# Attention weights of the first layer's edge pass: a second copy in PSUM, sharing the constants' bank, for scaling the values

A Trainium2 kernel in raw Bass, reviewed for correctness before it was run.

## The reference

~~~python
import numpy as np
import jax
import jax.numpy as jnp
def _softmax(x, axis=-1):
    return jax.nn.softmax(x, axis=axis)
def _gelu(x):
    return jax.nn.gelu(x, approximate=True)
def _silu(x):
    return jax.nn.silu(x)
def _sigmoid(x):
    return jax.nn.sigmoid(x)
def _layernorm(x, axis=-1, eps=1e-05):
    m = jnp.mean(x, axis=axis, keepdims=True)
    v = jnp.var(x, axis=axis, keepdims=True)
    return (x - m) / jnp.sqrt(v + eps)
def _scatter_add(tgt, idx, src, axis=0):
    return tgt.at[idx].add(src)
def _segment_sum(src, seg, n):
    return jax.ops.segment_sum(src, seg, n)
kernel_name = 'mk_gnn_resnorm_d2_gnn_r8_0d7f06'
def setup_inputs(seed: int=0):
    np.random.seed(seed)
    _w = jnp.asarray
    def _rec_inputs():
        import jax
        import jax.numpy as jnp
        _gk = jax.random.key(seed)
        x = -0.000202 + 1 * jax.random.normal(jax.random.fold_in(_gk, 1), (12500, 128), jnp.float32)
        _s = jax.random.randint(jax.random.fold_in(_gk, 2), (100000,), 0, 12500, jnp.int32)
        _d = jax.random.randint(jax.random.fold_in(_gk, 3), (100000,), 0, 12500, jnp.int32)
        _loop = jnp.arange(12500, dtype=jnp.int32)
        src = jnp.concatenate([_s, _d, _loop])
        dst = jnp.concatenate([_d, _s, _loop])
        _o = jnp.argsort(dst, stable=True)
        src = src[_o]
        dst = dst[_o]
        edge_attr_128 = -4.21973e-05 + 0.999841 * jax.random.normal(jax.random.fold_in(_gk, 11), (212500, 128), jnp.float32)
        return (x, src, dst, edge_attr_128)
    x, src, dst, edge_attr_128 = _rec_inputs()
    def _L0_gnn_setup():
        import jax, jax.numpy as jnp
        import numpy as np
        NUM_HEADS = 8
        BN_EPS = 1e-05
        ATTN_EPS = 1e-06
        key = jax.random.key(seed)
        N, E, D = (6250, 75000, 128)
        ks = jax.random.split(key, 7)
        s = 1.0 / np.sqrt(D).astype(np.float32)
        return {'x': jax.random.normal(ks[0], (N, D), jnp.float32), 'edge_attr': jax.random.normal(ks[1], (E, D), jnp.float32), 'WQ': jax.random.normal(ks[2], (D, D), jnp.float32) * s, 'WK': jax.random.normal(ks[3], (D, D), jnp.float32) * s, 'WV': jax.random.normal(ks[4], (D, D), jnp.float32) * s, 'WE': jax.random.normal(ks[5], (D, D), jnp.float32) * s, 'bn_gamma': jnp.ones((D,), jnp.float32), 'bn_beta': jnp.zeros((D,), jnp.float32), 'edge_index': jax.random.randint(ks[6], (2, E), 0, N, dtype=jnp.int32)}
    _L0_gnn_all = _L0_gnn_setup()
    _L0_gnn_in = {k: v for k, v in _L0_gnn_all.items() if k in ('WQ', 'WK', 'WV', 'WE', 'bn_gamma', 'bn_beta')}
    del _L0_gnn_all
    def _L1_gnn_setup():
        import jax, jax.numpy as jnp
        import numpy as np
        NEG_SLOPE = 0.2
        BN_EPS = 1e-05
        SM_EPS = 1e-16
        def _bn_relu(h, gamma, beta):
            mu = h.mean(axis=0)
            var = ((h - mu) ** 2).mean(axis=0)
            return jax.nn.relu((h - mu) * jax.lax.rsqrt(var + BN_EPS) * gamma + beta)
        N, E, C = (6250, 100000, 128)
        key = jax.random.key(seed)
        ks = jax.random.split(key, 12)
        s = 1.0 / np.sqrt(C)
        return {'x': jax.random.normal(ks[0], (N, C), jnp.float32), 'edge_index': jax.random.randint(ks[1], (2, E), 0, N, jnp.int64), 'W': jax.random.uniform(ks[2], (C, C), jnp.float32, -s, s), 'att_src': jax.random.uniform(ks[3], (C,), jnp.float32, -s, s), 'att_dst': jax.random.uniform(ks[4], (C,), jnp.float32, -s, s), 'bias_gat': jnp.zeros((C,), jnp.float32), 'W1': jax.random.uniform(ks[5], (C, C), jnp.float32, -s, s), 'b1': jax.random.uniform(ks[6], (C,), jnp.float32, -s, s), 'g1': jnp.ones((C,), jnp.float32), 'be1': jnp.zeros((C,), jnp.float32), 'W2': jax.random.uniform(ks[7], (C, C), jnp.float32, -s, s), 'b2': jax.random.uniform(ks[8], (C,), jnp.float32, -s, s), 'g2': jnp.ones((C,), jnp.float32), 'be2': jnp.zeros((C,), jnp.float32)}
    _L1_gnn_all = _L1_gnn_setup()
    _L1_gnn_in = {k: v for k, v in _L1_gnn_all.items() if k in ('W', 'att_src', 'att_dst', 'bias_gat', 'W1', 'b1', 'g1', 'be1', 'W2', 'b2', 'g2', 'be2')}
    del _L1_gnn_all
    return {'x': x, 'src': src, 'dst': dst, 'edge_attr_128': edge_attr_128, 'L0_gnn_WQ': _L0_gnn_in['WQ'], 'L0_gnn_WK': _L0_gnn_in['WK'], 'L0_gnn_WV': _L0_gnn_in['WV'], 'L0_gnn_WE': _L0_gnn_in['WE'], 'L0_gnn_bn_gamma': _L0_gnn_in['bn_gamma'], 'L0_gnn_bn_beta': _L0_gnn_in['bn_beta'], 'L1_gnn_W': _L1_gnn_in['W'], 'L1_gnn_att_src': _L1_gnn_in['att_src'], 'L1_gnn_att_dst': _L1_gnn_in['att_dst'], 'L1_gnn_bias_gat': _L1_gnn_in['bias_gat'], 'L1_gnn_W1': _L1_gnn_in['W1'], 'L1_gnn_b1': _L1_gnn_in['b1'], 'L1_gnn_g1': _L1_gnn_in['g1'], 'L1_gnn_be1': _L1_gnn_in['be1'], 'L1_gnn_W2': _L1_gnn_in['W2'], 'L1_gnn_b2': _L1_gnn_in['b2'], 'L1_gnn_g2': _L1_gnn_in['g2'], 'L1_gnn_be2': _L1_gnn_in['be2']}
def reference(x, src, dst, edge_attr_128, L0_gnn_WQ, L0_gnn_WK, L0_gnn_WV, L0_gnn_WE, L0_gnn_bn_gamma, L0_gnn_bn_beta, L1_gnn_W, L1_gnn_att_src, L1_gnn_att_dst, L1_gnn_bias_gat, L1_gnn_W1, L1_gnn_b1, L1_gnn_g1, L1_gnn_be1, L1_gnn_W2, L1_gnn_b2, L1_gnn_g2, L1_gnn_be2):
    import jax
    import jax.numpy as jnp
    def _L0_gnn_ref(x, edge_attr, WQ, WK, WV, WE, bn_gamma, bn_beta, edge_index):
        import jax, jax.numpy as jnp
        import numpy as np
        NUM_HEADS = 8
        BN_EPS = 1e-05
        ATTN_EPS = 1e-06
        N, D = x.shape
        H = NUM_HEADS
        dh = D // H
        Q = (x @ WQ).reshape(N, H, dh)
        K = (x @ WK).reshape(N, H, dh)
        V = (x @ WV).reshape(N, H, dh)
        Eh = (edge_attr @ WE).reshape(-1, H, dh)
        src, dst = (edge_index[0], edge_index[1])
        score = K[src] * Q[dst] / jnp.sqrt(jnp.float32(dh)) * Eh
        score = jnp.exp(jnp.clip(score.sum(-1, keepdims=True), -5.0, 5.0))
        msg = V[src] * score
        wV = jax.ops.segment_sum(msg, dst, num_segments=N)
        Z = jax.ops.segment_sum(score, dst, num_segments=N)
        h_attn = (wV / (Z + ATTN_EPS)).reshape(N, D)
        h = x + h_attn
        mean = h.mean(axis=0)
        var = jnp.mean((h - mean) ** 2, axis=0)
        return (h - mean) * jax.lax.rsqrt(var + BN_EPS) * bn_gamma + bn_beta
    def _L1_gnn_ref(x, edge_index, W, att_src, att_dst, bias_gat, W1, b1, g1, be1, W2, b2, g2, be2):
        import jax, jax.numpy as jnp
        import numpy as np
        NEG_SLOPE = 0.2
        BN_EPS = 1e-05
        SM_EPS = 1e-16
        def _bn_relu(h, gamma, beta):
            mu = h.mean(axis=0)
            var = ((h - mu) ** 2).mean(axis=0)
            return jax.nn.relu((h - mu) * jax.lax.rsqrt(var + BN_EPS) * gamma + beta)
        N = x.shape[0]
        loops = jnp.arange(N, dtype=edge_index.dtype)
        src = jnp.concatenate([edge_index[0], loops])
        dst = jnp.concatenate([edge_index[1], loops])
        xl = x @ W
        a_src = xl @ att_src
        a_dst = xl @ att_dst
        e = jax.nn.leaky_relu(a_src[src] + a_dst[dst], NEG_SLOPE)
        m = jax.ops.segment_max(e, dst, num_segments=N)
        e = jnp.exp(e - m[dst])
        denom = jax.ops.segment_sum(e, dst, num_segments=N)
        alpha = e / (denom[dst] + SM_EPS)
        out = jax.ops.segment_sum(alpha[:, None] * xl[src], dst, num_segments=N) + bias_gat
        h = _bn_relu(out @ W1 + b1, g1, be1)
        h = _bn_relu(h @ W2 + b2, g2, be2)
        return h + x
    edge_index = jnp.stack([src, dst])
    x = _layernorm(x + _L0_gnn_ref(x, edge_attr_128, L0_gnn_WQ, L0_gnn_WK, L0_gnn_WV, L0_gnn_WE, L0_gnn_bn_gamma, L0_gnn_bn_beta, edge_index), axis=-1)
    x = _layernorm(x + _L1_gnn_ref(x, edge_index, L1_gnn_W, L1_gnn_att_src, L1_gnn_att_dst, L1_gnn_bias_gat, L1_gnn_W1, L1_gnn_b1, L1_gnn_g1, L1_gnn_be1, L1_gnn_W2, L1_gnn_b2, L1_gnn_g2, L1_gnn_be2), axis=-1)
    return x
_drawn_inputs = setup_inputs
def setup_inputs(seed=0):
    import zlib
    import numpy as np
    out = dict(_drawn_inputs(seed))
    spreads = {'L0_gnn_bn_gamma': (1.0, 0.2),
     'L0_gnn_bn_beta': (0.0, 0.1),
     'L1_gnn_bias_gat': (0.0, 0.8),
     'L1_gnn_g1': (1.0, 0.2),
     'L1_gnn_be1': (0.0, 0.279),
     'L1_gnn_g2': (1.0, 0.2),
     'L1_gnn_be2': (0.0, 0.1)}
    factors = {'L1_gnn_b1': 8.0, 'L1_gnn_b2': 8.0}
    for name, (base, spread) in spreads.items():
        noise = np.random.default_rng([zlib.crc32(name.encode()), seed]).standard_normal(out[name].shape)
        drawn = base * np.exp(spread * noise) if base else spread * noise
        out[name] = jnp.asarray(drawn.astype(out[name].dtype))
    for name, factor in factors.items():
        out[name] = (out[name] * factor).astype(out[name].dtype)
    return out
~~~

## The kernel before

This version passed the check below.

Parts that the change does not touch are left out, as marked.

~~~python
from contextlib import ExitStack
import concourse.bass as bass
from concourse import mybir
F32 = mybir.dt.float32
I32 = mybir.dt.int32
ALU = mybir.AluOpType
ACT = mybir.ActivationFunctionType
AX = mybir.AxisListType.X
P = 128
D = 128
H = 8
DH = D // H
N = 12500
E = 212500
G = 512
NG = -(-N // G)
NP = NG * G
T = G // P
NB = NP // P
CE = 512
K = CE // P
U, V = 8, 16
B = 8
STAGES = 3
NC = -(-(-(-E // CE)) // V) * V
CR = 104
CJ = NC // CR
W = 64
SG = N // NG
ROW1 = 132
LAST = E - (NC - 1) * CE
FAR_ROW = 32
SHIFTS = N // W + 1
FAR = 1.0e6
MASKED = -1.0e30
NORM_EPS = 1e-5
PIECES = ((0, 3), (3, 12), (12, NG))
DEN_PIECES = ((0, 2), (2, 9), (9, 17), (17, NG))
XK_PIECES = ((0, 2), (2, 6), (6, 11), (11, 18), (18, NG))
LEAD = 2
DMA_LEAD = 16
ATTN_EPS = 1e-6
SM_EPS = 1e-16
ROW0 = 2 * D + H
SLOPE = 0.2
CLIP = 5.0
# ... lines 47 to 61 left out
def counted(nc, ctx, m, name):
    m["used"].append(ctx.enter_context(nc.semaphore(name)))
# ... lines 64 to 117 left out
def build(nc, xt, xk, src_cols, dst_rows, dst_cols, edges, weights, vectors, out):
    with ExitStack() as ctx:
        def sb(name, shape, dt=F32):
            return ctx.enter_context(nc.sbuf_tensor(name, shape, dt))
        def dram(name, shape, dt=F32):
            return nc.dram_tensor(name, shape, dt, kind="Internal").ap()
# ... lines 124 to 132 left out
        m["inv_row1"] = dram("inv_row1", [NP])
        m["local_table"] = dram("local_table", [NC, CE])
        m["base_table"] = dram("base_table", [NC], I32)
        m["far_table"] = dram("far_table", [NC], I32)
# ... lines 137 to 145 left out
        m["passed"] = ctx.enter_context(nc.semaphore("passed"))
        m["rows_in"] = [ctx.enter_context(nc.semaphore(f"rows_in{i}")) for i in range(V)]
# ... lines 148 to 162 left out
def edges0(nc, m, xk, src_cols, dst_rows, dst_cols, edges, weights, vectors):
    with ExitStack() as ctx:
        sem = lambda name: counted(nc, ctx, m, name)
        sb = lambda name, shape, dt=F32: ctx.enter_context(nc.sbuf_tensor(name, shape, dt))
        ps = lambda name, shape: ctx.enter_context(nc.psum_tensor(name, shape, F32))
# ... lines 168 to 174 left out
        q_stored = [sem(f"q_stored{s}") for s in range(2)]
        rows = acc[0:CR, 0, 0:CJ * CE].rearrange("p (j e) -> p j e", e=CE)
        low = acc[0:CR, 0, CJ * CE:2 * CJ * CE].rearrange("p (j e) -> p j e", e=CE)
        rows_i = acc[0:CR, 0, 2 * CJ * CE:3 * CJ * CE].bitcast(I32).rearrange("p (j e) -> p j e", e=CE)
        cols_i = acc[:, 0, 3 * CJ * CE:3 * CJ * CE + NC * K].bitcast(I32).rearrange("p (c k) -> p c k", k=K)
        nodes_x = acc[:, 1, :].rearrange("p (g k q) -> p g k q", k=T, q=P)
        base_f = sb("base_f", [P, CJ])
        base_i = sb("base_i", [P, CJ], I32)
        far_f = sb("far_f", [P, CJ])
        far_i = sb("far_i", [P, CJ], I32)
        base_all_i = sb("base_all_i", [P, NC], I32)
        base_all = sb("base_all", [P, NC])
        far_row = sb("far_row", [P, NC + 1])
        kv_out = sb("kv_out", [P, STAGES, T, 2 * D])
        q_out = sb("q_out", [P, 2, T, D])
        kv_rows = m["kv_table"].rearrange("(g p k) d -> g p (k d)", k=T, p=P)
        q_rows = m["q_table"].rearrange("(g p k) d -> g p (k d)", k=T, p=P)
        src_in = [sem(f"src_in{i}") for i in range(2)]
        edge_in = [sem(f"edge_in{u}") for u in range(4)]
        window_in = [sem(f"window_in{u}") for u in range(4)]
        kv_in = m["rows_in"][0:U]
        local_in = [sem(f"local_in{u}") for u in range(4)]
        local_ready, local_stored, line_made = sem("local_ready"), sem("local_stored"), sem("line_made")
        hot_ready, hott_ready = sem("hot_ready"), sem("hott_ready")
        sums_out, turned = sem("sums_out"), sem("spread_and_turned")
        gated, scored = sem("gated"), sem("scored")
        weighed, valued, summed, added = sem("weighed"), sem("valued"), sem("summed"), sem("added")
        mult, clear = sem("mult"), sem("cleared")
        idx = sb("idx", [P, 2, B * K], I32)
        eat = sb("eat", [P, 4, CE])
        qw = sb("qw", [W, 4, D])
        local = sb("local", [W, 4, CE])
        line = sb("line", [P, 1])
        kv = sb("kv_g", [P, U, K, ROW0])
        hot = sb("hot", [P, 4, K, W])
        hott = sb("hott", [W, 2, CE])
        prod = sb("prod", [P, CE])
        score = sb("score", [P, 2, K * H])
        sums = sb("sums", [W, 2, D + H])
        ps_pair = ps("ps_pair", [P, 2, 2, CE])
        ps_eh = ps_pair[:, 0].rearrange("p b (k d) -> p b k d", d=D)
        ps_q = ps_pair[:, 1].rearrange("p b (k d) -> p b k d", d=D)
        ps_sum = ps("ps_sum", [P, 2, CE // 2])
        ps_turn = ps("ps_turn", [P, 2, CE])
        ps_iota = ps("ps_iota", [P, CE])[:, 0:W]
        regs = ctx.enter_context(ExitStack())
        block = ctx.enter_context(nc.Block())
        @block.sync
        def _(sp):
            sp.dma_start(rows_i, dst_rows.rearrange("(p j) e -> p j e", j=CJ)).then_inc(rows_in, 16)
            sp.dma_start(cols_i, dst_cols).then_inc(cols_in, 16)
            def load_src(first, i):
                sp.dma_start(idx[:, i], src_cols[:, bass.ds(first, B * K)]).then_inc(src_in[i], 16)
            def load_edges(c, u):
                sp.dma_start(eat[:, u % 4], edges[bass.ds(c, 1)].rearrange("a d e -> d (a e)")).then_inc(edge_in[u % 4], 16)
            bases = base_registers(sp, regs, V, "sp0_base")
            def load_window(u, j):
                base = known_base(nc, sp, bases[j])
                sp.dma_start(qw[:, u % 4], m["q_table"][bass.ds(base, W), :]).then_inc(window_in[u % 4], 16)
            def load_local(c, u):
                sp.dma_start(local[:, u % 4], m["local_table"][bass.ds(c, 1), :].partition_broadcast(W)).then_inc(local_in[u % 4], 16)
            load_src(0, 0)
            load_src(B * K, 1)
            sp.wait_ge(base_ready, 1)
            sp.dma_start(m["base_table"].rearrange("(p j) -> p j", j=CJ), base_i[0:CR, :]).then_inc(base_stored, 16)
            sp.dma_start(m["far_table"].rearrange("(p j) -> p j", j=CJ), far_i[0:CR, :]).then_inc(base_stored, 16)
            def store_kv(g):
                sp.wait_ge(taken, 2 * g + 2)
                sp.dma_start(kv_rows[g], kv_out[:, g % STAGES].rearrange("p k d -> p (k d)")).then_inc(kv_stored[g % STAGES], 16)
            sp.wait_ge(local_ready, 1)
            sp.dma_start(m["local_table"].rearrange("(p j) e -> p j e", j=CJ), low).then_inc(local_stored, 16)
            for g in range(6):
                store_kv(g)
            sp.wait_ge(base_stored, 32)
            sp.dma_start(m["base_row"][0:1, 0:NC], m["base_table"].unsqueeze(0)).then_inc(base_back, 16)
            sp.dma_start(m["base_row"][FAR_ROW:FAR_ROW + 1, 0:NC], m["far_table"].unsqueeze(0)).then_inc(base_back, 16)
            sp.dma_start(base_all_i[:], m["base_table"].partition_broadcast(P)).then_inc(base_back, 16)
            for g in range(6, NG):
                store_kv(g)
            sp.wait_ge(local_stored, 16)
            for u in range(4):
                load_local(u, u)
                load_edges(u, u)
            for g in range(NG):
# ... lines 259 to 279 left out
        def _(pool):
# ... lines 281 to 294 left out
            def gather(c, v, last=False):
# ... lines 296 to 299 left out
                for k in range(-(-LAST // P) if last else K):
                    nc.gpsimd.indirect_dma_start(
                        out=kv[:, u, k, 0:2 * D], out_offset=None, in_=m["kv_table"],
                        in_offset=bass.IndirectOffsetOnAxis(ap=idx[:, i, u * K + k:u * K + k + 1],
                                                            axis=0)).then_inc(kv_in[u], 16)
# ... lines 305 to 315 left out
        def _(pe):
# ... lines 317 to 349 left out
            def sum_up(c, u):
# ... lines 351 to 354 left out
                for k in range(K):
                    mm = nc.tensor.matmul(ps_sum[0:W, b, 0:D + H], hot[:, u % 4, k], kv[:, u, k, D:ROW0],
                                          start=(k == 0), stop=(k == K - 1))
                mm.then_inc(summed, 1)
# ... lines 359 to 361 left out
                pe.wait_ge(added, c - 1 + LEAD)
                nc.tensor.matmul(ps_turn[:, b, 0:W], sums[:, b, 0:D], m["ident"][0:W, 0:W], start=True, stop=True)
                nc.tensor.matmul(ps_turn[0:H, b, W:2 * W], sums[:, b, D:D + H], m["ident"][0:W, 0:W],
                                 start=True, stop=True).then_inc(turned, 1)
            spread_out(0, 0, True)
            spread_out(1, 1, True)
            def body(c, u, peeled):
                sum_up(c, u)
                if not (peeled and c + 2 >= NC):
                    spread_out(c + 2, (u + 2) % U)
                turn_sums(c, u)
            over_chunks(pe, body, NC, U)
        @block.scalar
        def _(act):
            act.dma_start(m["w"][:], weights).then_inc(weights_in, 16)
            for piece, (first, end) in enumerate(XK_PIECES):
                act.dma_start(acc[:, 1, first * G:end * G], xk[:, first * G:end * G]).then_inc(xk_in[piece], 16)
            act.dma_start(m["vec"][:], vectors).then_inc(weights_in, 16)
            lead(act, [sums_out], LEAD)
            for g in range(NG):
                if g >= STAGES:
                    act.wait_ge(kv_stored[g % STAGES], 16 * (g // STAGES))
                for half in range(2):
                    act.wait_ge(projected, 2 * g + half + 1)
                    nc.scalar.activation(kv_out[:, g % STAGES, 2 * half:2 * half + 2].rearrange("p k d -> p (k d)"),
                                         ps_pair[:, g % 2, half], ACT.Identity).then_inc(taken, 1)
            for g in range(NG):
                if g >= 2:
                    act.wait_ge(q_stored[g % 2], 16 * (g // 2))
                act.wait_ge(projected, 2 * NG + g + 1)
                nc.scalar.activation(q_out[:, g % 2].rearrange("p k d -> p (k d)"), ps_pair[:, 1 - g % 4 // 2, g % 2],
                                     ACT.Identity, scale=DH ** -0.5).then_inc(taken, 1)
            def keep_sums(c, u):
                b = u % 2
                act.wait_ge(summed, c + 1 + LEAD)
                act.wait_ge(turned, c - 1 + LEAD)
                nc.scalar.copy(sums[:, b], ps_sum[0:W, b, 0:D + H]).then_inc(sums_out, 1)
            def weigh(c, u):
                act.wait_ge(scored, c + 1)
                nc.scalar.activation(kv[:, u, :, 2 * D:ROW0], score[:, u % 2].rearrange("p (k h) -> p k h", h=H),
                                     ACT.Exp).then_inc(weighed, 1)
            weigh(0, 0)
            def body(c, u, peeled):
                keep_sums(c, u)
                if not (peeled and c + 1 >= NC):
                    weigh(c + 1, (u + 1) % U)
            over_chunks(act, body, NC, U)
        @block.vector
        def _(dve):
            do = Steps(dve, step).ordered
            dve.wait_ge(rows_in, 16)
            do(nc.vector.tensor_copy(rows, rows_i))
            do(nc.vector.tensor_scalar(low, rows, 0.0, FAR, ALU.is_lt, ALU.mult))
            do(nc.vector.tensor_tensor(low, low, rows, ALU.add))
            do(nc.vector.tensor_reduce(base_f[0:CR, :], low, AX, ALU.min))
            do(nc.vector.tensor_reduce(far_f[0:CR, :], rows, AX, ALU.max))
            do(nc.vector.tensor_copy(base_i[0:CR, :], base_f[0:CR, :]))
            do(nc.vector.tensor_tensor(far_f[0:CR, :], far_f[0:CR, :], base_f[0:CR, :], ALU.subtract))
            nc.vector.tensor_copy(far_i[0:CR, :], far_f[0:CR, :]).then_inc(base_ready, 1)
            dve.wait_ge(base_ready, 1)
            nc.vector.tensor_tensor(low, rows, base_f[0:CR, :].unsqueeze(2).to_broadcast([CR, CJ, CE]),
                                    ALU.subtract).then_inc(local_ready, 1)
            dve.wait_ge(cols_in, 16)
            do(nc.vector.tensor_copy(m["dst_local"][:], cols_i))
            dve.sem_inc(scratch_free, 1)
            dve.wait_ge(base_back, 48)
            do(nc.vector.tensor_copy(base_all[:], base_all_i[:]))
            do(nc.vector.tensor_tensor(m["dst_local"][:], m["dst_local"][:],
                                       base_all[:].unsqueeze(2).to_broadcast([P, NC, K]), ALU.subtract))
            reach = far_row[FAR_ROW:FAR_ROW + 1]
            do(nc.vector.tensor_copy(reach[:, 0:NC], m["base_row"][FAR_ROW:FAR_ROW + 1, 0:NC]))
            do(nc.vector.tensor_reduce(reach[:, NC:NC + 1], reach[:, 0:NC], AX, ALU.max))
            do(nc.vector.tensor_copy(m["base_row"][FAR_ROW:FAR_ROW + 1, NC:NC + 1], reach[:, NC:NC + 1]))
            dve.wait_ge(made, 5)
            do(nc.vector.memset(ps_turn[:, :, 0:2 * W], 0.0))
            do(nc.vector.tensor_copy(ps_iota, m["iota"][:]))
            lead(dve, [gated, added], LEAD)
            def one_hot(c, u):
                nc.vector.tensor_tensor(hot[:, u % 4],
                                        m["dst_local"][:, bass.ds(c, 1), :].rearrange("p a k -> p (a k)")
                                        .unsqueeze(2).to_broadcast([P, K, W]),
                                        ps_iota.unsqueeze(1).to_broadcast([P, K, W]),
                                        ALU.is_equal).then_inc(hot_ready, 1)
            def one_hot_turned(c, u):
                dve.wait_ge(local_in[u % 4], landed(c, u % 4, 16, 4))
                nc.vector.tensor_scalar(hott[:, u % 2], local[:, u % 4], line[0:W], None, ALU.is_equal).then_inc(hott_ready, 1)
            def attend(c, u):
                b = u % 2
                short = 16 * (K - -(-LAST // P)) if isinstance(c, int) and c == NC - 1 else 0
                flat = lambda v: v.rearrange("p k d -> p (k d)")
                dve.wait_ge(turned, c + 1)
                dve.wait_ge(kv_in[u], landed(c, u, 16 * K, U) - short)
                nc.vector.tensor_tensor(prod[:].rearrange("p (k d) -> p k d", d=D), ps_q[:, b],
                                        kv[:, u, :, 0:D], ALU.mult).then_inc(mult, 1)
                dve.wait_ge(mult, c * 2 + 1)
                nc.vector.tensor_tensor(prod[:], prod[:], flat(ps_eh[:, b]), ALU.mult).then_inc(gated, 1)
                dve.wait_ge(gated, c + 1 + LEAD)
                nc.vector.tensor_reduce(score[:, b], prod[:].rearrange("p (h d) -> p h d", d=DH), AX,
                                        ALU.add).then_inc(mult, 1)
                dve.wait_ge(mult, c * 2 + 2)
                nc.vector.tensor_scalar(score[:, b], score[:, b], CLIP, -CLIP, ALU.min, ALU.max).then_inc(scored, 1)
            def value(c, u):
                dve.wait_ge(weighed, c + 1)
                values = kv[:, u, :, D:2 * D].rearrange("p k (h d) -> p k h d", d=DH)
                nc.vector.tensor_tensor(values, values, kv[:, u, :, 2 * D:ROW0].unsqueeze(3).to_broadcast([P, K, H, DH]),
                                        ALU.mult).then_inc(valued, 1)
            bases = base_registers(dve, regs, U, "dve0_base")
            def add_up(c, u):
                b = u % 2
                window = acc[:, 0:2, bass.ds(known_base(nc, dve, bases[u]), W)]
                dve.wait_ge(turned, c + 1 + LEAD)
                dve.wait_ge(added, c + LEAD)
                nc.vector.tensor_tensor(window, window, ps_turn[:, b, 0:2 * W].rearrange("p (a w) -> p a w", w=W),
                                        ALU.add).then_inc(added, 1)
            for c in range(3):
                one_hot(c, c)
            one_hot_turned(0, 0)
            one_hot_turned(1, 1)
            dve.wait_ge(projected, 3 * NG)
            nc.vector.memset(acc[:, 1], ATTN_EPS).then_inc(clear, 1)
            attend(0, 0)
            one_hot_turned(2, 2)
            value(0, 0)
            dve.wait_ge(clear, 2)
            def body(c, u, peeled):
                if u == 0:
                    load_bases(dve, m, bases, c)
                if not (peeled and c + 1 >= NC):
                    attend(c + 1, (u + 1) % U)
                if not (peeled and c + 3 >= NC):
                    one_hot(c + 3, (u + 3) % U)
                    one_hot_turned(c + 3, (u + 3) % U)
                if not (peeled and c + 1 >= NC):
                    value(c + 1, (u + 1) % U)
                add_up(c, u)
            over_chunks(dve, body, NC, U)
def far_windows0(nc, m, src_cols, edges):
    with ExitStack() as ctx:
        sem = lambda name: counted(nc, ctx, m, name)
        sb = lambda name, shape, dt=F32: ctx.enter_context(nc.sbuf_tensor(name, shape, dt))
        ps = lambda name, shape: ctx.enter_context(nc.psum_tensor(name, shape, F32))
        src_in, edge_in, kv_in = sem("far0_src_in"), sem("far0_edge_in"), sem("far0_kv_in")
        hot_ready, turned, copied = sem("far0_hot_ready"), sem("far0_turned"), sem("far0_copied")
        spread, scored, weighed = sem("far0_spread"), sem("far0_scored"), sem("far0_weighed")
        valued, summed, added, step = sem("far0_valued"), sem("far0_summed"), sem("far0_added"), sem("far0_step")
        idx = sb("far0_idx", [P, K], I32)
        eat = sb("far0_eat", [P, CE])
        qw = sb("far0_qw", [W, D])
        kv = sb("far0_kv", [P, K, 2 * D])
        nodes = sb("far0_nodes", [P, W])
        hot = sb("far0_hot", [P, K, W])
        hott = sb("far0_hott", [W, CE])
        prod, score, pex = sb("far0_prod", [P, K, D]), sb("far0_score", [P, K * H]), sb("far0_pex", [P, K, H])
        ps_hott = ps("far0_ps_hott", [P, CE])
        ps_eh, ps_q, ps_sum = ps("far0_ps_eh", [P, K, D]), ps("far0_ps_q", [P, K, D]), ps("far0_ps_sum", [P, CE])
        block = ctx.enter_context(nc.Block())
        @block.sync
# ... lines 519 to 527 left out
        def _(pool):
            def body(c, j, visit):
                pool.wait_ge(src_in, visit * 16)
                alone(pool, m["passed"])
                for k in range(K):
                    nc.gpsimd.indirect_dma_start(
                        out=kv[:, k], out_offset=None, in_=m["kv_table"],
                        in_offset=bass.IndirectOffsetOnAxis(ap=idx[:, k:k + 1], axis=0)).then_inc(kv_in, 16)
            over_far_windows(pool, m, body)
        @block.tensor
        def _(pe):
            def body(c, j, visit):
# ... lines 540 to 554 left out
                for k in range(K):
                    nc.tensor.matmul(ps_sum[:, 0:W], kv[:, k, D:2 * D], hot[:, k], start=(k == 0), stop=(k == K - 1))
                for k in range(K):
                    mm = nc.tensor.matmul(ps_sum[0:H, W:2 * W], pex[:, k], hot[:, k], start=(k == 0), stop=(k == K - 1))
# ... lines 559 to 561 left out
        def _(act):
            def body(c, j, visit):
                act.wait_ge(turned, visit)
                nc.scalar.copy(hott[:], ps_hott[0:W, :]).then_inc(copied, 1)
                act.wait_ge(scored, visit)
                nc.scalar.activation(pex[:].rearrange("p k h -> p (k h)"), score[:], ACT.Exp).then_inc(weighed, 1)
            over_far_windows(act, m, body)
        @block.vector
        def _(dve):
            dve.sem_inc(step, 4)
            def body(c, j, visit):
                do = Steps(dve, step, visit * 4).ordered
                do(nc.vector.tensor_tensor(nodes[:], m["iota"][:], m["shifts"][:, bass.ds(j, 1)].to_broadcast([P, W]),
                                           ALU.add))
                nc.vector.tensor_tensor(hot[:], m["dst_local"][:, bass.ds(c, 1), :].rearrange("p a k -> p (a k)")
                                        .unsqueeze(2).to_broadcast([P, K, W]),
                                        nodes[:].unsqueeze(1).to_broadcast([P, K, W]),
                                        ALU.is_equal).then_inc(hot_ready, 1)
                dve.wait_ge(spread, visit)
                dve.wait_ge(kv_in, visit * (16 * K))
                do(nc.vector.tensor_tensor(prod[:], ps_q[:], kv[:, :, 0:D], ALU.mult))
                do(nc.vector.tensor_tensor(prod[:], prod[:], ps_eh[:], ALU.mult))
                do(nc.vector.tensor_reduce(score[:], prod[:].rearrange("p k (h d) -> p (k h) d", d=DH), AX, ALU.add))
                nc.vector.tensor_scalar(score[:], score[:], CLIP, -CLIP, ALU.min, ALU.max).then_inc(scored, 1)
                dve.wait_ge(weighed, visit)
                values = kv[:, :, D:2 * D].rearrange("p k (h d) -> p k h d", d=DH)
                nc.vector.tensor_tensor(values, values, pex[:].unsqueeze(3).to_broadcast([P, K, H, DH]),
                                        ALU.mult).then_inc(valued, 1)
                base = window_base(nc, dve, m, c, j)
# ... lines 591 to 611 left out
def nodes0(nc, m, xt):
    with ExitStack() as ctx:
        done_with, m["used"] = m["used"], []
        sem = lambda name: counted(nc, ctx, m, name)
        sb = lambda name, shape, dt=F32: ctx.enter_context(nc.sbuf_tensor(name, shape, dt))
        ps = lambda name, shape: ctx.enter_context(nc.psum_tensor(name, shape, F32))
# ... lines 618 to 644 left out
        xl = sb("xl", [P, 4, T, ROW1])
        ps_rows = ps("ps_rows", [P, 4, 512])
        ps_wide = ps("ps_wide", [P, 2, G])
        ps_small = ps("ps_small", [P, 2, 512])
        ps_xl = ps_rows.rearrange("p b (k d) -> p (b k) d", d=2 * D)
        table = m["xl_table"].rearrange("(g k p) d -> g p k d", k=T, p=P)
        den_part = [acc[0:H, 1, first * G:end * G].rearrange("h (a n) -> h a n", a=DH) for first, end in DEN_PIECES]
        inv_part = [inv[:, first * G // DH:end * G // DH] for first, end in DEN_PIECES]
        block = ctx.enter_context(nc.Block())
        @block.sync
# ... lines 655 to 750 left out
        def _(dve):
            do = Steps(dve, h_step).ordered
            nc.vector.tensor_copy(heads[:].rearrange("p (b d) -> p b d", d=DH),
                                  m["ident"][0:H, 0:H].unsqueeze(2).to_broadcast([H, H, DH])).then_inc(heads_made, 1)
            nc.vector.memset(over_d[:], 1.0 / D).then_inc(prepared, 1)
            nc.vector.tensor_scalar(centre_w[:], m["ident"][:], 1.0 / D, None, ALU.subtract).then_inc(prepared, 1)
# ... lines 757 to 796 left out
            def scale_rows(g):
# ... lines 798 to 802 left out
                nc.vector.tensor_tensor(xl[:, g % 4], ps_xl[:, at(g % 2, T), 0:ROW1],
                                        rate[:, at(g, T)].unsqueeze(2).to_broadcast([P, T, ROW1]), ALU.mult).then_inc(scaled, 1)
            do(nc.vector.tensor_tensor(shift[:], mv[:, 0:1], scale[:], ALU.mult))
            nc.vector.tensor_tensor(shift[:], vec[:, BETA0:BETA0 + 1], shift[:], ALU.subtract).then_inc(shift_ready, 1)
# ... lines 807 to 818 left out
def edges1(nc, m, src_cols):
    with ExitStack() as ctx:
        sem = lambda name: ctx.enter_context(nc.semaphore(name))
        sb = lambda name, shape, dt=F32: ctx.enter_context(nc.sbuf_tensor(name, shape, dt))
        ps = lambda name, shape: ctx.enter_context(nc.psum_tensor(name, shape, F32))
# ... lines 824 to 829 left out
        max_step, shifted = sem("max_step"), sem("shifted")
        weighed, summed, rescaled, added, set_up = sem("weighed1"), sem("summed1"), sem("rescaled"), sem("added1"), sem("set_up")
        max_written, slots_summed = sem("max_written"), sem("slots_summed")
        ad_turned, ad_copied, ad_stored = sem("ad_turned"), sem("ad_copied"), sem("ad_stored")
# ... lines 834 to 846 left out
        pws = sb("pws", [P, 2, W])
        ps_lg = ps("ps_lg", [P, 4, G])
        lg, fade = ps_lg[:, :, 0:K * W].rearrange("p b (k w) -> p b k w", w=W), ps_lg[:, :, K * W:(K + 1) * W]
        ps_tops = ps("ps_tops", [P, 2, G])
        ps_top, ps_max = ps_tops[:, :, 0:P], ps_tops[:, :, P:P + W]
        ps_sum = ps("ps_sum1", [P, 2, CE // 2])
        ps_iota = ps("ps_iota1", [P, G])[:, 0:W]
        regs = ctx.enter_context(ExitStack())
        block = ctx.enter_context(nc.Block())
# ... lines 856 to 910 left out
        def _(pe):
            lead(pe, [summed], LEAD)
            nc.tensor.matmul(ps_tops[0:NB, 0, 0:P], both[:, :, 1], m["ident"][:], start=True, stop=True).then_inc(ad_turned, 1)
            def spread_rate(g):
                if g >= 2:
                    pe.wait_ge(x1_ready, g - 1)
                for k in range(T):
                    mm = nc.tensor.matmul(ps_lg[:, g % 2, at(k, P)], rate[:, g * T + k:g * T + k + 1].to_broadcast([P, P]),
                                          m["ident"][:], start=True, stop=True)
                mm.then_inc(rate_spread, 1)
            def spread_self(g):
# ... lines 922 to 924 left out
                for k in range(T):
                    mm = nc.tensor.matmul(ps_lg[:, 2 + g % 2, at(k, P)],
                                          self_logit[:, g * T + k:g * T + k + 1].to_broadcast([P, P]),
                                          m["ident"][:], start=True, stop=True)
                mm.then_inc(self_spread, 1)
# ... lines 930 to 946 left out
            def spread_max(c, u):
                pe.wait_ge(column, c + 1)
                mm = nc.tensor.matmul(ps_max[:, u % 2, 0:W], col[:, u % 2:u % 2 + 1].to_broadcast([W, P]),
                                      m["ident"][0:W, 0:W], start=True, stop=True)
                if isinstance(c, int) and c == NC - 1:
# ... lines 952 to 972 left out
        def _(act):
            lead(act, [weighed], LEAD)
            act.wait_ge(ad_turned, 1)
            nc.scalar.copy(ad, ps_tops[0:NB, 0, 0:P]).then_inc(ad_copied, 1)
# ... lines 977 to 983 left out
            def weigh(c, u, j, first=False):
# ... lines 985 to 989 left out
                nc.scalar.copy(third[:, bass.ds(base, W)], newm[:, b]).then_inc(max_written, 1)
                nc.scalar.activation(fade[:, u % 4], drop[:, b], ACT.Exp)
                nc.scalar.activation(pw[:, b], lg[:, u % 4], ACT.Exp).then_inc(weighed, 1)
            def logits(c, u, first=False):
                if not first:
                    act.wait_ge(weighed, c - 3 + LEAD)
                act.wait_ge(ad_in[u % U], landed(c, u % U, 16, U))
                short = 16 * (K - -(-LAST // P)) if isinstance(c, int) and c == NC - 1 else 0
# ... lines 998 to 1016 left out
        def _(dve):
            nc.vector.memset(ones, 1.0).then_inc(set_up, 1)
            nc.vector.tensor_copy(ps_iota, m["iota"][:]).then_inc(set_up, 1)
            dve.wait_ge(set_up, 2)
            nc.vector.tensor_tensor(self_logit, both[:, :, 0], both[:, :, 1], ALU.add).then_inc(self_step, 1)
# ... lines 1022 to 1040 left out
            def find_off(c, u):
# ... lines 1042 to 1044 left out
                nc.vector.tensor_tensor(off[:], m["dst_local"][:, bass.ds(c, 1), :].rearrange("p a k -> p (a k)")
                                        .unsqueeze(2).to_broadcast([P, K, W]),
                                        ps_iota.unsqueeze(1).to_broadcast([P, K, W]),
                                        ALU.not_equal).then_inc(off_ready, 1)
            def mask(c, u):
# ... lines 1050 to 1070 left out
            def shift(c, u, running):
                b = u % 2
                dve.wait_ge(max_step, c + 1)
                nc.vector.tensor_tensor(drop[:, b], running, newm[:, b], ALU.subtract)
                nc.vector.tensor_tensor(lg[:, u % 4], lg[:, u % 4], newm[:, b].unsqueeze(1).to_broadcast([P, K, W]),
                                        ALU.subtract).then_inc(shifted, 1)
            def sum_slots(c, u):
                dve.wait_ge(weighed, c + 1 + LEAD)
                nc.vector.tensor_reduce(pws[:, u % 2], pw[:, u % 2].rearrange("p k w -> p w k"), AX,
                                        ALU.add).then_inc(slots_summed, 1)
            def rescale(c, u, j):
                window = acc[:, 0:2, bass.ds(known_base(nc, dve, bases[j]), W)]
                dve.wait_ge(weighed, c + 1 + LEAD)
                nc.vector.tensor_tensor(window, window, fade[:, u % 4].unsqueeze(1).to_broadcast([P, 2, W]),
                                        ALU.mult).then_inc(rescaled, 1)
                return window
# ... lines 1087 to 1125 left out
def far_windows1(nc, m, src_cols):
    with ExitStack() as ctx:
        sem = lambda name: ctx.enter_context(nc.semaphore(name))
        sb = lambda name, shape, dt=F32: ctx.enter_context(nc.sbuf_tensor(name, shape, dt))
        ps = lambda name, shape: ctx.enter_context(nc.psum_tensor(name, shape, F32))
# ... lines 1131 to 1133 left out
        column, spread, shifted = sem("far1_column"), sem("far1_spread"), sem("far1_shifted")
        weighed, summed, added, step = sem("far1_weighed"), sem("far1_summed"), sem("far1_added"), sem("far1_step")
        idx = sb("far1_idx", [P, K], I32)
        adw = sb("far1_adw", [P, W])
# ... lines 1138 to 1142 left out
        col = sb("far1_col", [W, 1])
        ps_top, ps_max, ps_sum = ps("far1_ps_top", [P, G]), ps("far1_ps_max", [P, G]), ps("far1_ps_sum", [P, CE])
        acc, third = m["acc"], m["third"]
        block = ctx.enter_context(nc.Block())
# ... lines 1147 to 1165 left out
        def _(pe):
            pe.wait_ge(ones_set, 1)
            def body(c, j, visit):
# ... lines 1169 to 1171 left out
                pe.wait_ge(column, visit)
                nc.tensor.matmul(ps_max[:, 0:W], col[:].to_broadcast([W, P]), m["ident"][0:W, 0:W],
                                 start=True, stop=True).then_inc(spread, 1)
                pe.wait_ge(weighed, visit)
                for k in range(K):
                    nc.tensor.matmul(ps_sum[:, 0:W], xg[:, k, 0:D], pw[:, k], start=(k == 0), stop=(k == K - 1))
# ... lines 1178 to 1182 left out
        def _(act):
            def body(c, j, visit):
# ... lines 1185 to 1190 left out
                act.wait_ge(shifted, visit)
                nc.scalar.activation(fade[:], drop[:], ACT.Exp)
                nc.scalar.copy(third[:, bass.ds(base, W)], newm[:])
                nc.scalar.activation(pw[:], lg[:], ACT.Exp).then_inc(weighed, 1)
            over_far_windows(act, m, body)
        @block.vector
        def _(dve):
            nc.vector.memset(ones[:], 1.0).then_inc(ones_set, 1)
            dve.sem_inc(step, 6)
            def body(c, j, visit):
                do = Steps(dve, step, visit * 6).ordered
                do(nc.vector.tensor_tensor(nodes[:], m["iota"][:], m["shifts"][:, bass.ds(j, 1)].to_broadcast([P, W]),
                                           ALU.add))
                do(nc.vector.tensor_tensor(off[:], m["dst_local"][:, bass.ds(c, 1), :].rearrange("p a k -> p (a k)")
                                           .unsqueeze(2).to_broadcast([P, K, W]),
                                           nodes[:].unsqueeze(1).to_broadcast([P, K, W]), ALU.not_equal))
                dve.wait_ge(summed_logit, visit)
# ... lines 1208 to 1219 left out
                window = acc[:, 0:2, bass.ds(base, W)]
                dve.wait_ge(weighed, visit)
                do(nc.vector.tensor_tensor(window, window, fade[:].unsqueeze(1).to_broadcast([P, 2, W]), ALU.mult))
                dve.wait_ge(summed, visit)
# ... lines 1224 to 1227 left out
def nodes1(nc, m, out):
    with ExitStack() as ctx:
        sem = lambda name: ctx.enter_context(nc.semaphore(name))
        sb = lambda name, shape, dt=F32: ctx.enter_context(nc.sbuf_tensor(name, shape, dt))
        ps = lambda name, shape: ctx.enter_context(nc.psum_tensor(name, shape, F32))
# ... lines 1233 to 1262 left out
        def _(sp):
            sp.dma_start(m["den_row1"].unsqueeze(0), acc[0:1, 1, :]).then_inc(den_out, 16)
            sp.wait_ge(den_out, 16)
            sp.dma_start(den[:], m["den_row1"].rearrange("(p n) -> p n", p=P)).then_inc(den_in, 16)
# ... lines 1267 to 1432 left out
_WEIGHTS = ["L0_gnn_WQ", "L0_gnn_WK", "L0_gnn_WV", "L0_gnn_WE", "L1_gnn_W", "L1_gnn_W1", "L1_gnn_W2"]
_VECTORS = ["L0_gnn_bn_gamma", "L0_gnn_bn_beta", "L1_gnn_att_src", "L1_gnn_att_dst", "L1_gnn_bias_gat", "L1_gnn_b1",
            "L1_gnn_g1", "L1_gnn_be1", "L1_gnn_b2", "L1_gnn_g2", "L1_gnn_be2"]
def kernel(**inputs):
# ... lines 1437 to 1454 left out
    args = [nc.dram_tensor(f"in_{n}", a.shape, mybir.dt.from_np(a.dtype), kind="ExternalInput").ap()
            for n, a in arrays.items()]
    out = nc.dram_tensor("out", (NP, D), F32, kind="ExternalOutput").ap()
# ... lines 1458 to 1461 left out
~~~

## The change

The exponentiated scores are written twice by ScalarE. One copy goes into the gathered row in SBUF, where the matmul needs it for the denominators. The other goes into a double-buffered PSUM area beside the iota constant. VectorE's `value` then takes its broadcast weight operand from PSUM and keeps only one SBUF input, so it need not use the read interface shared with GpSimd, which is busy issuing gathers. No new bank is needed, because the iota uses only 64 of its bank's 512 columns.

~~~diff
--- before.py
+++ after.py
@@ -215,9 +215,11 @@
         ps_eh = ps_pair[:, 0].rearrange("p b (k d) -> p b k d", d=D)
         ps_q = ps_pair[:, 1].rearrange("p b (k d) -> p b k d", d=D)
         ps_sum = ps("ps_sum", [P, 2, CE // 2])
         ps_turn = ps("ps_turn", [P, 2, CE])
-        ps_iota = ps("ps_iota", [P, CE])[:, 0:W]
+        ps_const = ps("ps_const", [P, CE])
+        ps_iota = ps_const[:, 0:W]
+        ps_weights = ps_const[:, W:W + 2 * K * H].rearrange("p (b k h) -> p b k h", k=K, h=H)
         regs = ctx.enter_context(ExitStack())
         block = ctx.enter_context(nc.Block())
         @block.sync
         def _(sp):
@@ -397,10 +399,11 @@
                 act.wait_ge(turned, c - 1 + LEAD)
                 nc.scalar.copy(sums[:, b], ps_sum[0:W, b, 0:D + H]).then_inc(sums_out, 1)
             def weigh(c, u):
                 act.wait_ge(scored, c + 1)
-                nc.scalar.activation(kv[:, u, :, 2 * D:ROW0], score[:, u % 2].rearrange("p (k h) -> p k h", h=H),
-                                     ACT.Exp).then_inc(weighed, 1)
+                scores = score[:, u % 2].rearrange("p (k h) -> p k h", h=H)
+                nc.scalar.activation(kv[:, u, :, 2 * D:ROW0], scores, ACT.Exp)
+                nc.scalar.activation(ps_weights[:, u % 2], scores, ACT.Exp).then_inc(weighed, 1)
             weigh(0, 0)
             def body(c, u, peeled):
                 keep_sums(c, u)
                 if not (peeled and c + 1 >= NC):
@@ -462,9 +465,9 @@
                 nc.vector.tensor_scalar(score[:, b], score[:, b], CLIP, -CLIP, ALU.min, ALU.max).then_inc(scored, 1)
             def value(c, u):
                 dve.wait_ge(weighed, c + 1)
                 values = kv[:, u, :, D:2 * D].rearrange("p k (h d) -> p k h d", d=DH)
-                nc.vector.tensor_tensor(values, values, kv[:, u, :, 2 * D:ROW0].unsqueeze(3).to_broadcast([P, K, H, DH]),
+                nc.vector.tensor_tensor(values, values, ps_weights[:, u % 2].unsqueeze(3).to_broadcast([P, K, H, DH]),
                                         ALU.mult).then_inc(valued, 1)
             bases = base_registers(dve, regs, U, "dve0_base")
             def add_up(c, u):
                 b = u % 2
~~~

## The check

The check is the build for the chip, then a run in the instruction-level simulator with its race detector on. The run must end, and the outputs must be finite and agree with the reference within bounds. The ways it can end:

A. it passes
B. a data race: two accesses to the same memory (SBUF, PSUM or DRAM) that nothing orders, a PSUM bank conflict among them
C. a semaphore race: a wait that different increments can meet, or an increment or clear that is not ordered with a wait and can change what the wait sees
D. deadlock or hang: instructions wait on each other for ever, whether the build finds the cycle, the simulator stops, or the run times out
E. NaN or inf turns up in an output or on the way
F. wrong values: finite, but they differ from the reference by more than the check allows
G. a read of memory that was never written or still holds another tile's data, or an access out of bounds
H. the build refuses the kernel: no space, an operand or instruction that the hardware rules do not allow, or a check of the builder such as low-precision accumulation
I. the chip stops the program with an error

## The review, before the run

**Space and shapes.** PSUM was already full: `ps_pair` takes 4 banks, `ps_sum` 1, `ps_turn` 2 and the iota 1. `ps_const` is that same last bank. `ps_weights` covers columns 64 to 127 (2·K·H = 64), so it overlaps neither the iota nor the end of the bank. `ps_weights[:, u % 2]` is [P, 4, 8], and broadcast over DH it matches `values`. The dtype is fp32. `value` has one PSUM input and one SBUF input, which is allowed.

**SBUF weights.** The first activation in `weigh` no longer carries an increment; the second does. ScalarE runs in order, and `edges1` already relies on the same form, with `fade` written before the `pw` activation that increments `weighed`. PE reads `kv[:, u, k, D:ROW0]` through `weighed`, then `value`, then `valued`. This is safe.

**Counts.** `weighed` still rises once per chunk, and `value` still waits for `c + 1`. No wait changes, so no new cycle appears and no count is off.

**`ps_weights` against itself.**
- Read after write: `dve.wait_ge(weighed, c + 1)` orders `value(c)` after the write.
- Write after read: `value(c)` comes before `attend(c + 1)` in VectorE's stream, and `attend(c + 1)` raises `scored`, which `weigh(c + 1)` awaits. So even the other half's write is ordered after `value(c)`.
- Both halves are written before they are read.

**`ps_const` as a bank.** This place deserves the least trust. Until now only VectorE touched this bank: `tensor_copy(ps_iota, ...)` once, then a read of `ps_iota` in every `one_hot`. Now ScalarE writes it in every chunk.

The Trainium skill's page on PSUM says that two engines touching one bank in the same 32-partition quadrant at once collide, even at disjoint columns. It names ScalarE against VectorE among the colliding pairs. Disjoint columns therefore do not help; ordering must cover the bank.

VectorE's body runs `attend(c + 1)`, `one_hot(c + 3)`, `one_hot_turned(c + 3)`, `value(c + 1)`. For c = 0:
- The last instruction of `attend(1)` raises `scored` to 2.
- ScalarE passes `act.wait_ge(scored, 2)` in `weigh(1)` and issues its two activations. The second writes `ps_weights[:, 1]` on all 128 partitions.
- VectorE goes straight on to `one_hot(3)`, which has no wait of its own and reads `ps_iota` on all 128 partitions.
- The next wait on `weighed` is in `value(1)`, after `one_hot(3)`.

Nothing orders the ScalarE write and the VectorE read in either direction. `hot_ready` from `one_hot(3)` does not gate `weigh(1)`.

The overlap is also likely in time. Each 32-element activation takes about 0.2 µs, so the PSUM write falls roughly 0.1 to 0.4 µs after `scored`. `one_hot` streams 256 fp32 elements at one per cycle, about 0.4 µs from the same moment.

The pattern recurs wherever c + 3 < NC = 416, which is 413 chunks. The neighbouring pairs are ordered: `one_hot(c + 2)` precedes `attend(c + 1)`, and `one_hot(c + 4)` follows the wait in `value(c + 1)`. `weigh(0, 0)` is safe too, because the prologue's `one_hot` calls precede `attend(0, 0)`, and only `one_hot_turned(2, 2)`, which reads SBUF, lies between.

The other loop banks keep their users apart. `ps_sum` is shared only by PE and ScalarE. `ps_turn` and `ps_pair` have separate banks per half, handed over by `turned`, `added` and `gated`.

**Numerics.** Both copies are Exp of the same clipped scores, so the values agree.

A repair would move `one_hot(c + 3)` behind the wait on `weighed`, or give the weights a bank that VectorE reads only after that wait.

Chances: A 0.09, B 0.84, C 0.01, D 0.01, E 0.01, F 0.01, G 0.01, H 0.01, I 0.01.

Forecast: B

## The result

The version failed with a data race.

~~~text
PsumBankConflict: PSUM bank conflict (core 0): Activation WRITE(ps_const) and the earlier DVE READ(ps_const) both use PSUM bank 7, partitions 0-31, and nothing orders them: the earlier instruction is DVE instruction #34 and engine Activation is only synchronized with DVE instructions through #33. Two engines may not access one 2048-byte PSUM bank within the same 32-partition quadrant at the same time, reads included and whether or not their bytes overlap (here partitions 0-127 on DVE and 0-127 on Activation): the bank is one single-ported RAM per partition and the hardware does not arbitrate. On trn2 the NEFF runs to completion and NRT reports TRAINIUM_NC_ERROR_TYPE_PSUM_COLLISION (NRT_EXEC_COMPLETED_WITH_ERR, code 1004), a colliding read can return corrupted data and a colliding Activation or DVE write is mostly dropped; measured for every pairing of a PE write, an Activation read or write and a DVE read or write in one block, clean across quadrants and across banks. Order the two with a semaphore wait, or put them on different banks. (neuron-cc's scheduler fences such pairs, in a pass concourse does not run; Tile serializes the accesses to each PSUM bank.)
Prior Instruction I-2514 : DVE TensorTensor out=[dt.float32@hot_set+768:[[1024, 128], [1, 256]]] in=[dt.float32@dst_local_set:R[DVE_tmp_2521][[1664, 128], [1, 4], [0, 64]], dt.float32@ps_const_set:[[512, 128], [0, 4], [1, 64]]] op=AluOpType.is_equal  update:S[hot_ready]++1
Current Instruction I-2308 : ACT Activation out=[dt.float32@ps_const_set+96:[[512, 128], [1, 32]]] in=[dt.float32@score_set+32:[[64, 128], [1, 32]], 0, 1, 0] func=ActivationFunctionType.Exp  update:S[weighed]++1
~~~

## The repair

A later version passed the same check. Against the failing version:

~~~diff
--- before.py
+++ after.py
@@ -210,21 +210,19 @@
         hott = sb("hott", [W, 2, CE])
         prod = sb("prod", [P, CE])
         score = sb("score", [P, 2, K * H])
         sums = sb("sums", [W, 2, D + H])
         ps_pair = ps("ps_pair", [P, 2, 2, CE])
         ps_eh = ps_pair[:, 0].rearrange("p b (k d) -> p b k d", d=D)
         ps_q = ps_pair[:, 1].rearrange("p b (k d) -> p b k d", d=D)
         ps_sum = ps("ps_sum", [P, 2, CE // 2])
         ps_turn = ps("ps_turn", [P, 2, CE])
-        ps_const = ps("ps_const", [P, CE])
-        ps_iota = ps_const[:, 0:W]
-        ps_weights = ps_const[:, W:W + 2 * K * H].rearrange("p (b k h) -> p b k h", k=K, h=H)
+        ps_weights = ps("ps_weights", [P, CE])[:, 0:K * H].rearrange("p (k h) -> p k h", h=H)
         regs = ctx.enter_context(ExitStack())
         block = ctx.enter_context(nc.Block())
         @block.sync
         def _(sp):
             sp.dma_start(rows_i, dst_rows.rearrange("(p j) e -> p j e", j=CJ)).then_inc(rows_in, 16)
             sp.dma_start(cols_i, dst_cols).then_inc(cols_in, 16)
             def load_src(first, i):
                 sp.dma_start(idx[:, i], src_cols[:, bass.ds(first, B * K)]).then_inc(src_in[i], 16)
             def load_edges(c, u):
@@ -396,19 +394,19 @@
             def keep_sums(c, u):
                 b = u % 2
                 act.wait_ge(summed, c + 1 + LEAD)
                 act.wait_ge(turned, c - 1 + LEAD)
                 nc.scalar.copy(sums[:, b], ps_sum[0:W, b, 0:D + H]).then_inc(sums_out, 1)
             def weigh(c, u):
                 act.wait_ge(scored, c + 1)
                 scores = score[:, u % 2].rearrange("p (k h) -> p k h", h=H)
                 nc.scalar.activation(kv[:, u, :, 2 * D:ROW0], scores, ACT.Exp)
-                nc.scalar.activation(ps_weights[:, u % 2], scores, ACT.Exp).then_inc(weighed, 1)
+                nc.scalar.activation(ps_weights, scores, ACT.Exp).then_inc(weighed, 1)
             weigh(0, 0)
             def body(c, u, peeled):
                 keep_sums(c, u)
                 if not (peeled and c + 1 >= NC):
                     weigh(c + 1, (u + 1) % U)
             over_chunks(act, body, NC, U)
         @block.vector
         def _(dve):
             do = Steps(dve, step).ordered
@@ -431,26 +429,24 @@
             do(nc.vector.tensor_copy(base_all[:], base_all_i[:]))
             do(nc.vector.tensor_tensor(m["dst_local"][:], m["dst_local"][:],
                                        base_all[:].unsqueeze(2).to_broadcast([P, NC, K]), ALU.subtract))
             reach = far_row[FAR_ROW:FAR_ROW + 1]
             do(nc.vector.tensor_copy(reach[:, 0:NC], m["base_row"][FAR_ROW:FAR_ROW + 1, 0:NC]))
             do(nc.vector.tensor_reduce(reach[:, NC:NC + 1], reach[:, 0:NC], AX, ALU.max))
             do(nc.vector.tensor_copy(m["base_row"][FAR_ROW:FAR_ROW + 1, NC:NC + 1], reach[:, NC:NC + 1]))
             dve.wait_ge(made, 5)
             do(nc.vector.memset(ps_turn[:, :, 0:2 * W], 0.0))
-            do(nc.vector.tensor_copy(ps_iota, m["iota"][:]))
             lead(dve, [gated, added], LEAD)
             def one_hot(c, u):
-                nc.vector.tensor_tensor(hot[:, u % 4],
-                                        m["dst_local"][:, bass.ds(c, 1), :].rearrange("p a k -> p (a k)")
-                                        .unsqueeze(2).to_broadcast([P, K, W]),
-                                        ps_iota.unsqueeze(1).to_broadcast([P, K, W]),
-                                        ALU.is_equal).then_inc(hot_ready, 1)
+                slots = m["dst_local"][:, bass.ds(c, 1), :].rearrange("p a k -> p (a k)")
+                for k in range(K):
+                    last = nc.vector.tensor_scalar(hot[:, u % 4, k], m["iota"][:], slots[:, k:k + 1], None, ALU.is_equal)
+                last.then_inc(hot_ready, 1)
             def one_hot_turned(c, u):
                 dve.wait_ge(local_in[u % 4], landed(c, u % 4, 16, 4))
                 nc.vector.tensor_scalar(hott[:, u % 2], local[:, u % 4], line[0:W], None, ALU.is_equal).then_inc(hott_ready, 1)
             def attend(c, u):
                 b = u % 2
                 short = 16 * (K - -(-LAST // P)) if isinstance(c, int) and c == NC - 1 else 0
                 flat = lambda v: v.rearrange("p k d -> p (k d)")
                 dve.wait_ge(turned, c + 1)
                 dve.wait_ge(kv_in[u], landed(c, u, 16 * K, U) - short)
@@ -460,19 +456,19 @@
                 nc.vector.tensor_tensor(prod[:], prod[:], flat(ps_eh[:, b]), ALU.mult).then_inc(gated, 1)
                 dve.wait_ge(gated, c + 1 + LEAD)
                 nc.vector.tensor_reduce(score[:, b], prod[:].rearrange("p (h d) -> p h d", d=DH), AX,
                                         ALU.add).then_inc(mult, 1)
                 dve.wait_ge(mult, c * 2 + 2)
                 nc.vector.tensor_scalar(score[:, b], score[:, b], CLIP, -CLIP, ALU.min, ALU.max).then_inc(scored, 1)
             def value(c, u):
                 dve.wait_ge(weighed, c + 1)
                 values = kv[:, u, :, D:2 * D].rearrange("p k (h d) -> p k h d", d=DH)
-                nc.vector.tensor_tensor(values, values, ps_weights[:, u % 2].unsqueeze(3).to_broadcast([P, K, H, DH]),
+                nc.vector.tensor_tensor(values, values, ps_weights.unsqueeze(3).to_broadcast([P, K, H, DH]),
                                         ALU.mult).then_inc(valued, 1)
             bases = base_registers(dve, regs, U, "dve0_base")
             def add_up(c, u):
                 b = u % 2
                 window = acc[:, 0:2, bass.ds(known_base(nc, dve, bases[u]), W)]
                 dve.wait_ge(turned, c + 1 + LEAD)
                 dve.wait_ge(added, c + LEAD)
                 nc.vector.tensor_tensor(window, window, ps_turn[:, b, 0:2 * W].rearrange("p (a w) -> p a w", w=W),
                                         ALU.add).then_inc(added, 1)
~~~

## Which parts matter

Each of these was run through the same check:

- only the part of the repair at lines 219 to 221 (from `ps_const = ps("ps_const", [P, CE])`) of the failing version: was refused by the build ("AssertionError: activation free size mismatch: AP[0] has 8 elements per partition, AP[1] has 32 elements per partition /   line 149, in build: edges0(nc, m, xk, src_cols, dst_rows, dst_cols, edges, weights, vectors) /   line 374, in edges0: @block.scalar")
- only the part of the repair at lines 405 to 405 (from `nc.scalar.activation(ps_weights[:, u % 2], scores, ACT.Exp).then_inc(w`) of the failing version: was refused by the build ("AssertionError: activation free size mismatch: AP[0] has 64 elements per partition, AP[1] has 32 elements per partition /   line 149, in build: edges0(nc, m, xk, src_cols, dst_rows, dst_cols, edges, weights, vectors) /   line 376, in edges0: @block.scalar")
- only the part of the repair at lines 440 to 447 (from `do(nc.vector.tensor_copy(ps_iota, m["iota"][:]))`) of the failing version: passed the check
- only the part of the repair at lines 469 to 469 (from `nc.vector.tensor_tensor(values, values, ps_weights[:, u % 2].unsqueeze`) of the failing version: was refused by the build ("ValueError: Cannot broadcast to fewer dimensions /   line 149, in build: edges0(nc, m, xk, src_cols, dst_rows, dst_cols, edges, weights, vectors) /   line 412, in edges0: @block.vector")

## Why

**The fault.** Before the change, bank 7 held only the iota constant, and within this block only VectorE is shown using it. The change placed `ps_weights = ps_const[:, W:W + 2 * K * H]` in the same 2 KiB bank. It also made ScalarE write there in every chunk: `nc.scalar.activation(ps_weights[:, u % 2], scores, ACT.Exp).then_inc(weighed, 1)`. Columns 64 to 127 do not overlap the iota in columns 0 to 63. A bank, however, must be kept to one engine at a time as a whole within each 32-partition quadrant.

**The order of events.** VectorE's body runs `attend(c + 1)`, `one_hot(c + 3)`, `one_hot_turned(c + 3)`, `value(c + 1)`.

- The last instruction of `attend(c + 1)` raises `scored` to c + 2.
- That satisfies `act.wait_ge(scored, c + 1)` in ScalarE's `weigh(c + 1)`, whose own value is c + 2. ScalarE then writes bank 7.
- VectorE moves on to `one_hot(c + 3)`. It has no wait of its own and reads `ps_iota` in bank 7.
- VectorE first waits for `weighed` in `value(c + 1)`, which is later in its stream.

ScalarE is therefore ordered behind VectorE only up to the instruction that raised `scored`. The next VectorE instruction and the ScalarE write are free to coincide.

**The message.** The ScalarE output at `ps_const_set+96` is W + 32, so it is the odd half, and its input `score_set+32` agrees. The VectorE output `hot_set+768` is 3 · 256, so it is slot 3 of `hot`. The `dst_local` operand is indexed by a register, which places the instruction in the loop. All this fits `weigh(c + 1)` against `one_hot(c + 3)` with c a multiple of 4. The phrase "only synchronized with DVE instructions through #33", one short of #34, fits a read that directly follows the instruction that raised `scored`. Counted from 1 over the compute instructions printed in VectorE's block, the last instruction of `attend(1)` is #33 and `one_hot(3)` is #34, so the numbers fit the loop's first trip, though the message does not say how it counts.

**The repair.** The part at lines 440 to 447 passed the check alone. It drops the copy into `ps_iota` and makes `one_hot` compare `m["iota"][:]` with `slots[:, k:k + 1]`, one `tensor_scalar` per k. `one_hot` then has no PSUM operand. The users left in bank 7 are ScalarE's write and the read in `value`, and they are ordered both ways:

- `value(c)` waits for `weighed`.
- `value(c)` precedes `attend(c + 1)`, which raises the `scored` count that `weigh(c + 1)` awaits.

This is a cure, because the conflicting access is gone. The checker is not merely silenced.

The parts at 219 to 221, 405 and 469 are not needed to remove the race. They remove the unused iota view and make the weights single-buffered. Each was refused alone because the shapes no longer matched (8 against 32 elements, 64 against 32, and a broadcast error), so those runs say nothing about the race. The passing run of 440 to 447 kept the two halves, which shows that single buffering was not needed. It is safe by the same chain through `scored`.

**What is not settled.** Moving `one_hot(c + 3)` behind `value(c + 1)` would also order the pair by the code shown, but was not run. The old copy into `ps_iota` precedes `attend(0, 0)` in VectorE's stream, so by itself it looks harmless; that too was not run. Nothing shows whether the four-instruction `one_hot` costs or saves time.

## On a chip

Yes: the page "PSUM — Partial Sum Buffer" of the Trainium skill reports that ScalarE and VectorE accesses to one bank and quadrant that coincide raise an error, even at disjoint columns, with status 1004 at the end of the run. It also says that colliding reads mostly return wrong data, while a write that collided only with a read, as here, landed intact, so it is the one-hot rows that could be wrong. Whether the two overlap in a given trip depends on timing, which no run on a chip shows.

## The review in hindsight

The review was right, in both letter and place. The deciding step was to treat the bank, not the columns, as the thing to be ordered: "Disjoint columns therefore do not help; ordering must cover the bank." It then walked VectorE's stream past the increment of `scored` and found that `one_hot(3)` comes before the next wait on `weighed`. The half it named for c = 0, and the slot of `hot` that `one_hot(3)` fills, match the operands in the tool's message.

One step was stated more firmly than it was shown. "Nothing orders the ScalarE write and the VectorE read in either direction" was argued from `scored`, `weighed` and `hot_ready`. In ScalarE's body, `keep_sums(c, u)` stands before `weigh(c + 1, ...)` and waits for `summed` and `turned`, and these could carry an order from VectorE by way of PE. Counting would have closed this as far as the code is shown: `act.wait_ge(summed, c + 1 + LEAD)` asks for `sum_up(c)`, which reads `hot` of chunk c only, and `act.wait_ge(turned, c - 1 + LEAD)` asks for still older PE work. Neither needs chunk c + 3, though PE's own waits are partly in lines left out. The tool's message confirms the conclusion.

## What to carry to other kernels

When a new buffer goes into the free columns of a PSUM bank that is already in use, list every engine that touches any column of that bank, and check each pair for a semaphore order in both directions, reads included. A constant kept in PSUM counts as well: its reads need no data from the other engine, so they often have no wait at all. After each increment that releases another engine, look at everything the releasing engine does before its own next wait on the released engine; a wait on something else orders the two only if it carries an order from the released engine by way of a third. If the constant also exists in SBUF, reading it there takes those reads out of the bank; the users that remain still have to be checked.
